# A change to a kernel

A Trainium2 kernel in raw Bass. Each change is traced through the code before it is run; then its result is given, and at the end why.

## The inputs

The reference program's inputs, by name, type and shape:

~~~text
L0_attn_x: float32 [4, 1024, 256]
L0_attn_miu_x: float32 [1, 1, 256]
L0_attn_lam: float32 [5, 1, 1, 256]
L0_attn_A: float32 [256, 160]
L0_attn_Bp: float32 [5, 32, 256]
L0_attn_td_miu: float32 [1, 1, 256]
L0_attn_tdA: float32 [256, 64]
L0_attn_tdB: float32 [64, 256]
L0_attn_u: float32 [4, 64]
L0_attn_Wk: float32 [256, 256]
L0_attn_Wv: float32 [256, 256]
L0_attn_Wr: float32 [256, 256]
L0_attn_Wo: float32 [256, 256]
L0_attn_Wg1: float32 [256, 160]
L0_attn_Wg2: float32 [160, 256]
L0_attn_gamma: float32 [256]
L0_attn_beta: float32 [256]
L0_ffn_Wr: float32 [256, 8]
L0_ffn_br: float32 [8]
L0_ffn_W1: float32 [8, 256, 512]
L0_ffn_b1: float32 [8, 512]
L0_ffn_W2: float32 [8, 512, 256]
L0_ffn_b2: float32 [8, 256]
~~~

## The kernel

This version passes the check below. Parts that the changes do not touch are left out, as marked.

~~~python
from contextlib import ExitStack
import numpy as np
import concourse.bass as bass
from concourse import mybir
F32 = mybir.dt.float32
F32R = mybir.dt.float32r
I32 = mybir.dt.int32
U32 = mybir.dt.uint32
ALU = mybir.AluOpType
ACT = mybir.ActivationFunctionType
AX = mybir.AxisListType
P = 128
NB, T, C = 4, 1024, 256
TOK = NB * T
CC = C // P
HEAD = 64
H2 = P // HEAD
NT = TOK // P
NCH = T // P
HID, E = 512, 8
HC = HID // P
LORA, NS = 32, 5
GR = NS * LORA
TDR = 64
GROUPS = CC * H2
EPS_LN = 1e-5
EPS_GN = 1e-5 * GROUPS
LEAF = 32
LEVELS = [0, 1, 2, 4, 8, 16]
UB = NB // 2
UN = UB * P
NU = 2 * NCH
FT = (TOK + E * (P - 1)) // P
FPT = FT // (NCH - 1)
MX, TDM, UU, LAM = [CC * n for n in range(4)]
NVEC = LAM + CC * NS
IDN, TRI, ONE = 0, P, 2 * P
NCONST = 3 * P
RANK8 = 0
TILE_AT = RANK8 + E * NT
TILE_NO = TILE_AT + E * NT
IOTA = TILE_NO + FT * (E - 1)
ROW = IOTA + P
SPARE = ROW + NT
NROUTE = SPARE + FT
CODES = NS * TOK
COLS = CC * UN
CHUNK_TOT = sum(COLS // B for B in (1, 2, 4, 8, 16, 32, 64))
NLEV = len(LEVELS)
NPAIR = NLEV + 2
LSTEP = 512 // (CC * UB)
NGROW = 7
NJ = 2 * NB
TC5 = NS * P
CSN, CRN = 64, 64
def seq(u, c):
    return 2 * c + u
def nth(u, c, n):
    return 2 * n + u + 1 if c == 0 else 5 * seq(u, c) + n + 1
def program(nc, io):
    with ExitStack() as ctx:
        def sb(name, shape, dt=F32):
            return ctx.enter_context(nc.sbuf_tensor(name, shape, dt))
# ... lines 64 to 70 left out
        wk, wr, wv, wo = (sb(n, [P, CC, C]) for n in ("wk", "wr", "wv", "wo"))
        wg1 = sb("wg1", [P, CC, GR])
        wg2 = sb("wg2", [P, 2, C])
        vec = sb("vec", [P, NVEC])
        gab = sb("gab", [P, 2, C])
# ... lines 76 to 78 left out
        S = sb("S", [P, 2, UB * CC, P])
# ... lines 80 to 83 left out
        dst_row = sb("dst_row", [P, FT], I32)
        spare = sb("spare", [P, FT])
        prob = sb("prob", [P, NT])
        expert = sb("expert", [1, FT], I32)
        small = sb("small", [P, 96])
        cd = sb("cd", [P, 2, NS, UN])
        mix = sb("mix", [P, 3, CC, UB, P])
        ba = sb("ba", [P, CC, UB, P])
        R = sb("R", [P, 2, CC, UB, P])
        K = sb("K", [P, 2, CC, UB, P])
        D = sb("D", [P, 2, 2 * CC * UN])
        V = sb("V", [P, 2, UB, C])
        tg = sb("tg", [P, 2, 2, UN])
        tw = sb("tw", [TDR, UN])
        AT = sb("AT", [P, 2, H2, CC, UB, P])
        AP_ = sb("AP_", [P, H2, CC, UB, LEAF])
        Ku = sb("Ku", [P, CC, UB, P])
        sq = sb("sq", [P, UB, C])
        yn = sb("yn", [P, UB, C])
        z = sb("z", [P, UB, C])
        Kt, zT = yn, sq
        res = sb("res", [P, 2, UB, C])
        xs = sb("xs", [P, 2, C])
        xsT = sb("xsT", [P, CC, P])
        hs = sb("hs", [P, HID])
# ... lines 109 to 113 left out
        PS = [ctx.enter_context(nc.psum_tensor(f"PS{n}", [P, 512], F32)) for n in range(4)]
        YB = ctx.enter_context(nc.psum_tensor("YB", [P, 1024], F32))
        G = PS[0:2]
        FA, FB = PS[2], PS[3]
        LL = ctx.enter_context(nc.psum_tensor("LL", [P, 1024], F32))
        L = [LL[:, 0:512], LL[:, 512:1024]]
        pairs = LL[:, :].rearrange("p (g n) -> p g n", n=LSTEP)
        Y, BB = YB[:, 0:512], YB[:, 512:1024]
        xn_d = nc.dram_tensor("xn_d", [1 + TOK, C], F32, kind="Internal").ap()
        ys_d = nc.dram_tensor("ys_d", [1 + TOK + FT * P, C], F32, kind="Internal").ap()
        cdh_d = nc.dram_tensor("cdh_d", [LORA, CODES], F32, kind="Internal").ap()
        cdl_d = nc.dram_tensor("cdl_d", [LORA, CODES], F32, kind="Internal").ap()
        at_d = nc.dram_tensor("at_d", [TOK, C], F32, kind="Internal").ap()
        s = {n: ctx.enter_context(nc.semaphore("s_" + n)) for n in (
# ... lines 128 to 130 left out
            "cr0 cr1 "
            "ba mm m x tA tw tB d km k vm v rm r gm tg "
            "ku lev a gr big spread "
            "kT kt y sq S_dec sm S_new gg va gv gy yg ym yb z zt zc om res0 res1 o st0 st1 "
            "xs0 xs1 b20 b21 fxt fx fhm fhc fht fh fym fy ys0 ys1 "
            "fg0 fg1 fg2 fg3 fa0 fa1 fa2 fa3 fs fl out").split()}
        def cvec(col, cc):
            return vec[:, col + cc:col + cc + 1]
        def flat(a):
            return a.rearrange("p b n -> p (b n)")
        def flat4(a):
            return a.rearrange("p c b n -> p (c b n)")
        def heads(a):
            return a.rearrange("p (g i) -> p g i", i=HEAD)
        def bcast(a, n):
            return a.rearrange("p (g o) -> p g o", o=1).broadcast_to([a.shape[0], a.shape[1], n])
        ident = con[:, IDN:IDN + P]
        aT = AT[:, 0].rearrange("p h c b n -> p (h c b n)")
        aT1 = AT[:, 1].rearrange("p h c b n -> p (h c b n)")
        rout = aT1[:, 0:NROUTE]
        xall = w1[:, 0:NT * C].rearrange("p (n c) -> p n c", n=NT)
        xxb = [D[:, u, :].rearrange("p (c n) -> p c n", c=CC) for u in range(2)]
        xtok = w2[:, 0:NT * C].rearrange("p (n c) -> p n c", n=NT)
        codes_f = [t[:, :, :, :, :].rearrange("p u c b n -> p (u c b n)")[:, 0:TC5] for t in (R, K)]
        cdf = cd[:, :, :, :].rearrange("p u s n -> p (u s n)")
        codes_h = [cdf[:, 2 * u * TC5:(2 * u + 1) * TC5] for u in range(2)]
        codes_l = [cdf[:, (2 * u + 1) * TC5:(2 * u + 2) * TC5] for u in range(2)]
        lgs = hs[:, 0:NT * E]
        wA = tg[:, 0, :, :].rearrange("p r n -> p (r n)")[:, 0:CC * GR].rearrange("p (c n) -> p c n", c=CC)
        wrt = hs[:, 256:256 + CC * E].rearrange("p (c n) -> p c n", c=CC)
        braw = mix[:, :, :, :, :].rearrange("p s c b n -> p (s c b n)")[:, 0:NS * C].rearrange("p (s n) -> p s n", s=NS)
        mhalf = small[:, 59:60]
        omx = small[:, 56:58]
        xdr = io["x"].rearrange("(j t p) c -> j p t c", j=NJ, t=4)
        xres = io["x"].rearrange("(u b k p) c -> k u p b c", u=2, b=UB, k=NCH)
        aout = at_d.rearrange("(u b k p) c -> k u p b c", u=2, b=UB, k=NCH)
        adr = at_d.rearrange("(b k p) c -> b p k c", b=NB, p=P)
        odr = io["out"].rearrange("(b k p) c -> b p k c", b=NB, p=P)
        xkr = xn_d[1:1 + TOK, :].rearrange("(j t p) c -> j p t c", j=NJ, t=4)
        ysr = ys_d[1:1 + TOK, :].rearrange("(b k p) c -> b p k c", b=NB, p=P)
        at_row = w1[:, 0:NT * P].rearrange("p (t n) -> p t n", n=P)
# ... lines 172 to 174 left out
        def xrow(j, shift):
            return xnT[:, :, j // 2, 512 * (j % 2) + shift:512 * (j % 2) + shift + 512]
        def moments_of(j):
            h = j % 2
            return (small[:, 64 * h:64 * h + 24].rearrange("p (t k) -> p t k", t=4),
                    small[:, 24 + 12 * h:32 + 12 * h].rearrange("p (t k) -> p t k", t=4),
                    small[:, 32 + 12 * h:36 + 12 * h], small[:, 88 + 4 * h:92 + 4 * h])
        def pair_of(j):
            return G if j % 2 == 0 else [FA, FB]
        def kept(d, j, t):
            return d[:, TC5 * (4 * j + t):TC5 * (4 * j + t + 1)]
        def xunit(u, c, shift):
            return xnT[:, :, UB * u:UB * (u + 1), c * P + shift:c * P + shift + P]
        def mixture(u, c, n):
            if (u, c) == (1, 0):
                return (yn, z, sq)[n % 3][:, :, :].rearrange("p b n -> p (b n)").rearrange("p (c b n) -> p c b n", c=CC, b=UB)
            return mix[:, n % 3, :, :, :]
        def mixed_in(u, c, n, cc):
            return mixture(u, c, n)[:, cc, :, :].rearrange("p b n -> p (b n)")
        def steps(u, c):
            if (u, c) == (1, 0):
                return xs[:, :, :].rearrange("p t c -> p (t c)").rearrange("p (c b n) -> p c b n", c=CC, b=UB)
            return ba[:, :, :, :]
        def totals(u, B):
            at = 0 if B == 1 else sum(COLS // b for b in (1, 2, 4, 8, 16, 32, 64) if b < B)
            return D[:, u, at:at + COLS // B]
        USE = {n: i for i, n in enumerate(("m0", "m1", "tw", "m2", "d", "k", "m3", "v", "m4", "r", "tg"))}
        def bank(u, c, name):
            return [FA, FB][USE[name] % 2] if (u, c) == (1, 0) else G[(USE[name] + u) % 2]
        def setup_done(eng):
            eng.wait_ge(s["sc"], NJ)
            eng.wait_ge(s["hm"], NJ)
            eng.wait_ge(s["h"], NJ)
            eng.wait_ge(s["hi"], NJ)
            eng.wait_ge(s["lo"], NJ)
            eng.wait_ge(s["ls"], 1)
        def tensor_program(pe):
# ... lines 212 to 222 left out
            def ln_logits(j):
                pe.wait_ge(s["tc"], j + 1)
                for t in range(4):
                    n = 4 * j + t
                    for cc in range(CC):
                        i1 = pe.matmul(L[0][:, n * E:(n + 1) * E], xrow(j, 1)[:, cc, t * P:(t + 1) * P], wrt[:, cc, :], start=(cc == 0), stop=(cc == 1))
                i1.then_inc(s["lg"])
# ... lines 230 to 239 left out
            def counts():
                oh = flat(res[:, 0, :, :])[:, 256:512]
                pe.wait_ge(s["step"], 8)
                pe.matmul(FA[:, 0:NT * E], con[:, TRI:TRI + P], oh, start=True, stop=True)
                pe.matmul(FB[:, 0:NT * E], con[:, ONE:ONE + P], oh, start=True, stop=True).then_inc(s["cnt"])
            def rows_of_tiles(g):
                pe.wait_ge(s["slot"], 6)
                pe.wait_ge(s["ohp"], g + 1)
                for t in range(8 * g, 8 * g + 8):
                    i1 = pe.matmul(Y[:, 0:FT], at_row[:, t, :], at_tile[:, t, :], start=(t == 0), stop=(t == NT - 1))
                if g == 3:
                    i1.then_inc(s["inv"])
            def mixed(u, c, n):
                q = seq(u, c)
                if n == 0:
                    pe.wait_ge(s[f"cr{u}"], CRN * (c + 1))
                    if q > 1:
                        pe.wait_ge(s["r"], q)
                    elif q:
                        pe.wait_ge(s["step"], 9)
                elif n == 1:
                    if q > 1:
                        pe.wait_ge(s["tg"], q)
                elif n == 2:
                    pe.wait_ge(s["m"], nth(u, c, 1))
                elif n == 3:
                    pe.wait_ge(s["d"], q + 1)
                else:
                    pe.wait_ge(s["m"], nth(u, c, 3))
                bk = bank(u, c, f"m{n}")
                for cc in range(CC):
                    i1 = pe.matmul(bk[:, cc * UN:(cc + 1) * UN], bst[:, n, cc * P:(cc + 1) * P], cd[:, u, n, :].bitcast(F32R), start=True, stop=True)
                i1.then_inc(s["mm"])
            def decay_down(u, c):
                q = seq(u, c)
                pe.wait_ge(s["x"], nth(u, c, 0))
                pe.wait_ge(s["m"], nth(u, c, 0))
                bk = bank(u, c, "tw")
                for cc in range(CC):
                    i1 = pe.matmul(bk[0:TDR, 0:UN], tdA[:, cc, :], mixed_in(u, c, 0, cc), start=(cc == 0), stop=(cc == 1))
                i1.then_inc(s["tA"])
            def decay_up(u, c):
                q = seq(u, c)
                pe.wait_ge(s["tw"], q + 1)
                bk = bank(u, c, "d")
                for cc in range(CC):
                    i1 = pe.matmul(bk[:, cc * UN:(cc + 1) * UN], tdB[:, cc * P:(cc + 1) * P], tw[:, :], start=True, stop=True)
                i1.then_inc(s["tB"])
            def project(u, c, name, w, n):
                for co in range(CC):
                    for cc in range(CC):
                        i1 = pe.matmul(bank(u, c, name)[:, co * UN:(co + 1) * UN], w[:, cc, co * P:(co + 1) * P], mixed_in(u, c, n, cc), start=(cc == 0), stop=(cc == 1))
                return i1
            def key(u, c):
                q = seq(u, c)
                pe.wait_ge(s["x"], nth(u, c, 1))
                pe.wait_ge(s["m"], nth(u, c, 2))
                project(u, c, "k", wk, 1).then_inc(s["km"])
            def value(u, c):
                q = seq(u, c)
                pe.wait_ge(s["x"], nth(u, c, 2))
                pe.wait_ge(s["k"], q + 1)
                bk = bank(u, c, "v")
                for b in range(UB):
                    for cc in range(CC):
                        i1 = pe.matmul(bk[:, b * C:(b + 1) * C], mixture(u, c, 2)[:, cc, b, :], wv[:, cc, :], start=(cc == 0), stop=(cc == 1))
                i1.then_inc(s["vm"])
            def receptance(u, c):
                q = seq(u, c)
                pe.wait_ge(s["x"], nth(u, c, 3))
                pe.wait_ge(s["v"], q + 1)
                project(u, c, "r", wr, 3).then_inc(s["rm"])
            def gate_down(u, c):
                q = seq(u, c)
                pe.wait_ge(s["x"], nth(u, c, 4))
                pe.wait_ge(s["m"], nth(u, c, 4))
                bk = bank(u, c, "tg")
                for k, (m0, m1) in enumerate(((0, P), (P, GR))):
                    for cc in range(CC):
                        i1 = pe.matmul(bk[0:m1 - m0, k * UN:(k + 1) * UN], wg1[:, cc, m0:m1], mixed_in(u, c, 4, cc), start=(cc == 0), stop=(cc == 1))
                i1.then_inc(s["gm"])
            def level(u, c, li):
                q = seq(u, c)
                if li == 0:
                    pe.wait_ge(s["ku"], q + 1)
                    pe.wait_ge(s["r"], q + 1)
                    if q:
                        pe.wait_ge(s["big"], 2 * q)
                else:
                    pe.wait_ge(s["a"], NLEV * q + li)
                    if li > 1:
                        pe.wait_ge(s["gr"], NGROW * q + li - 1)
                keys = Ku if li == 0 else K[:, u]
                for cc in range(CC):
                    for b in range(UB):
                        for k in range(P // LEAF):
                            at = slice(LEAF * k, LEAF * (k + 1))
                            for h in range(H2):
                                rows = slice(HEAD * h, HEAD * (h + 1))
                                now = R[rows, u, cc, b, at]
                                if li:
                                    B = LEVELS[li]
                                    now = now.rearrange("p (n h t) -> p n h t", h=2, t=B)[:, :, 1, :]
                                i1 = pe.matmul(pairs[at, (h * CC + cc) * UB + b, 0:LEAF if li == 0 else LEAF // 2], keys[rows, cc, b, at], now,
                                               start=True, stop=True, tile_position=(HEAD * h, LEAF * k))
                i1.then_inc(s["lev"])
            def block(u, c, B):
# ... lines 347 to 361 left out
            def key_back(u, c):
                q = seq(u, c)
                pe.wait_ge(s["gr"], NGROW * (q + 1))
                if q:
                    pe.wait_ge(s["o"], q)
                for b in range(UB):
                    for cc in range(CC):
                        i1 = pe.transpose(BB[:, b * C + cc * P:b * C + (cc + 1) * P], K[:, u, cc, b, :], ident)
                i1.then_inc(s["kT"])
            def read_out(u, c, b):
# ... lines 372 to 381 left out
                for cc in range(CC):
                    at = b * C + cc * P
                    pe.matmul(Y[:, at:at + P], R[:, u, cc, b, :], S[:, u, b * CC + cc, :], start=True, stop=False)
                    for h in range(H2):
                        i1 = pe.matmul(Y[:, at + HEAD * h:at + HEAD * (h + 1)], AT[:, u, h, cc, b, :],
                                       V[:, u, b, cc * P + h * HEAD:cc * P + (h + 1) * HEAD], start=False, stop=(h == H2 - 1))
                if b == UB - 1:
                    i1.then_inc(s["y"])
            def state(u, c):
                pe.wait_ge(s["kt"], seq(u, c) + 1)
                for b in range(UB):
                    for cc in range(CC):
                        for h in range(H2):
                            g = b * CC + cc
                            i1 = pe.matmul(BB[HEAD * h:HEAD * (h + 1), g * HEAD:(g + 1) * HEAD],
                                           Kt[:, b, cc * P + HEAD * h:cc * P + HEAD * (h + 1)], V[:, u, b, cc * P + h * HEAD:cc * P + (h + 1) * HEAD],
                                           start=True, stop=True, tile_position=(0, HEAD * h))
                i1.then_inc(s["sm"])
            def gate_up(u, c):
                q = seq(u, c)
                pe.wait_ge(s["tg"], q + 1)
                pe.wait_ge(s["S_new"], q + 1)
                for b in range(UB):
                    pe.matmul(BB[:, b * C:(b + 1) * C], tg[:, u, 0, b * P:(b + 1) * P], wg2[:, 0, :], start=True, stop=False)
                    i1 = pe.matmul(BB[:, b * C:(b + 1) * C], tg[0:GR - P, u, 1, b * P:(b + 1) * P], wg2[0:GR - P, 1, :], start=False, stop=True)
                i1.then_inc(s["gg"])
            def gated_back(u, c):
                pe.wait_ge(s["z"], seq(u, c) + 1)
                for b in range(UB):
                    for cc in range(CC):
                        i1 = pe.transpose(Y[:, b * C + cc * P:b * C + (cc + 1) * P], z[:, b, cc * P:(cc + 1) * P], ident)
                i1.then_inc(s["zt"])
            def output(u, c):
                pe.wait_ge(s["zc"], seq(u, c) + 1)
                for b in range(UB):
                    for cc in range(CC):
                        i1 = pe.matmul(BB[:, b * C:(b + 1) * C], zT[:, b, cc * P:(cc + 1) * P], wo[:, cc, :], start=(cc == 0), stop=(cc == 1))
                i1.then_inc(s["om"])
            number = {}
            def tokens(f):
                pe.wait_ge(s[f"xs{f % 2}"], 16 * (f // 2 + 1))
                if f == 0:
                    pe.wait_ge(s["ex"], 1)
                    pe.wait_ge(s["r"], 2)
                    pe.wait_ge(s["tg"], 2)
                else:
                    pe.wait_ge(s["fh"], f)
                for cc in range(CC):
                    i1 = pe.transpose(FA[:, cc * P:(cc + 1) * P], xs[:, f % 2, cc * P:(cc + 1) * P], ident)
                i1.then_inc(s["fxt"])
                number[f] = pe.value_load(expert[0:1, f:f + 1], min_val=0, max_val=E - 1)
            def hidden(f):
                pe.wait_ge(s["fx"], f + 1)
                if f:
                    pe.wait_ge(s["fy"], f)
                else:
                    pe.wait_ge(s["ew1"], 144)
                for cc in range(CC):
                    i1 = pe.matmul(FB[:, :], xsT[:, cc, :], w1[:, bass.ds(number[f] * (CC * HID) + cc * HID, HID)], start=(cc == 0), stop=(cc == 1))
                i1.then_inc(s["fhm"])
            def hidden_back(f):
                pe.wait_ge(s["fhc"], f + 1)
                for k in range(HC):
                    i1 = pe.transpose(FA[:, k * P:(k + 1) * P], hs[:, k * P:(k + 1) * P], ident)
                i1.then_inc(s["fht"])
            def down(f):
                pe.wait_ge(s["fh"], f + 1)
                if f == 0:
                    pe.wait_ge(s["ew2"], 128)
                for k in range(HC):
                    i1 = pe.matmul(FB[:, 0:C], hsT[:, k, :], w2[:, bass.ds(number[f] * (HC * C) + k * C, C)], start=(k == 0), stop=(k == HC - 1))
                i1.then_inc(s["fym"])
            for j in range(NJ + 1):
                if j < NJ:
                    ln_transpose(j)
                if j:
                    ln_logits(j - 1)
                    ln_codes(j - 1)
            counts()
            setup_done(pe)
            pe.wait_ge(s["bst"], 1)
            pe.wait_ge(s["w"], 192)
            mixed(0, 0, 0)
            mixed(1, 0, 0)
            mixed(0, 0, 1)
            mixed(1, 0, 1)
            decay_down(0, 0)
            decay_down(1, 0)
            mixed(0, 0, 2)
            decay_up(0, 0)
            rows_of_tiles(0)
            mixed(1, 0, 2)
            decay_up(1, 0)
            key(0, 0)
# ... lines 476 to 612 left out
        def vector_program(dve):
# ... lines 614 to 627 left out
            def normalise(j):
                st, mv, rs, nm = moments_of(j)
                dve.wait_ge(s["rs"], j + 1)
                dve.scalar_tensor_tensor(nm, mv[:, :, 0], -1.0, rs, ALU.mult, ALU.mult).then_inc(s["nm"])
                for t in (2, 3):
                    i1 = dve.tensor_scalar(xtok[:, 4 * j + t, :], xall[:, 4 * j + t, :], mv[:, t, 0:1], rs[:, t:t + 1], ALU.subtract, ALU.mult)
                i1.then_inc(s["xnd"])
            def shifted(j):
                dve.wait_ge(s["tc"], j + 1)
                dve.wait_ge(s["sc"], j + 1)
                for cc in range(CC):
                    i1 = dve.scalar_tensor_tensor(xxb[j % 2][:, cc, :], xrow(j, 0)[:, cc, :], cvec(MX, cc), xxb[j % 2][:, cc, :], ALU.mult, ALU.add)
                i1.then_inc(s["xx"])
            def low_codes(j):
                dve.wait_ge(s["hi"], j + 1)
                if j > 1:
                    dve.wait_ge(s[f"cl{j % 2}"], CSN * (j // 2))
                dve.tensor_tensor(codes_l[j % 2].bitcast(F32R), codes_f[j % 2], codes_h[j % 2], ALU.subtract).then_inc(s["lo"])
            def logits():
                dve.wait_ge(s["lg"], NJ)
                dve.tensor_tensor(Lg, L[0][:, 0:NT * E].rearrange("p (t e) -> p t e", e=E),
                                  brr[:, :].rearrange("p (o e) -> p o e", o=1).broadcast_to([P, NT, E]), ALU.add).then_inc(s["ls"])
            def weights():
                dve.wait_ge(s["c2"], 80)
                dve.tensor_copy(bst[:, :, :], braw).then_inc(s["step"])
                dve.wait_ge(s["step"], 1)
                at = slice(2 * LORA, 4 * LORA)
                dve.tensor_tensor(bst[at, :, :], braw[at, :, :], bst[at, :, :].bitcast(F32), ALU.subtract).then_inc(s["bst"])
            def centred():
                mwv = small[:, 48:56]
                wv3 = wv[:, :, :].rearrange("p c (h i) -> p (c h) i", i=HEAD)
                dve.wait_ge(s["w"], 192)
                dve.tensor_reduce(mwv, wv3, AX.X, ALU.add).then_inc(s["step"])
                dve.wait_ge(s["step"], 2)
                dve.tensor_scalar(mwv, mwv, 1.0 / HEAD, None, ALU.mult).then_inc(s["step"])
                dve.wait_ge(s["step"], 3)
                dve.tensor_tensor(wv3, wv3, bcast(mwv, HEAD), ALU.subtract).then_inc(s["wvc"])
            def area(n):
                return flat(res[:, n // 2, :, :])[:, 256 * (n % 2):256 * (n % 2) + 256].rearrange("p (t e) -> p t e", e=E)
            ex, oh, pre, tot = (area(n) for n in range(4))
            Lg = lgs.rearrange("p (t e) -> p t e", e=E)
            m1 = small[:, 0:NT]
            tl, en = small[:, 32:40], small[:, 40:48]
            rank8 = rout[:, RANK8:RANK8 + NT * E].rearrange("p (t e) -> p t e", e=E)
            def step(n, i1):
                i1.then_inc(s["step"])
                dve.wait_ge(s["step"], n)
            def probabilities():
                dve.wait_ge(s["ls"], 1)
                step(4, dve.tensor_reduce(m1, Lg, AX.X, ALU.max))
                dve.tensor_tensor(ex, Lg, bcast(m1, E), ALU.subtract).then_inc(s["step"])
                dve.wait_ge(s["exp"], 1)
                step(6, dve.tensor_reduce(m1, ex, AX.X, ALU.add))
                dve.reciprocal(m1, m1).then_inc(s["step"])
                dve.wait_ge(s["step"], 7)
                dve.tensor_tensor(ex, ex, bcast(m1, E), ALU.mult).then_inc(s["ve"])
                dve.wait_ge(s["ve"], NJ + 1)
                dve.tensor_reduce(prob[:, :], ex, AX.X, ALU.max).then_inc(s["ve"])
# ... lines 686 to 690 left out
                dve.wait_ge(s["ve"], NJ + 4)
                dve.tensor_reduce(m1, oh, AX.X, ALU.max).then_inc(s["ve"])
                dve.wait_ge(s["ve"], NJ + 5)
                dve.tensor_tensor(oh, rank8, bcast(m1, E), ALU.is_equal).then_inc(s["step"])
            def totals_of_tiles():
                dve.wait_ge(s["cnt"], 1)
                dve.tensor_copy(pre, FA[:, 0:NT * E].rearrange("p (t e) -> p t e", e=E))
                step(9, dve.tensor_copy(tot, FB[:, 0:NT * E].rearrange("p (t e) -> p t e", e=E)))
                for e in range(E):
                    i1 = dve.tensor_tensor_scan(ex[:, :, e], tot[:, :, e], tot[:, :, e], 0.0, ALU.add, ALU.bypass)
                step(10, i1)
            def tiles_of_experts():
                cnt = ex[:, NT - 1, :]
                cmp = lgs.rearrange("p (e j) -> p e j", e=E)
                tile_at = rout[:, TILE_AT:TILE_AT + E * NT].rearrange("p (e j) -> p e j", e=E)
                step(11, dve.tensor_tensor(cmp, bcast(cnt, NT), tile_at, ALU.is_gt))
                step(12, dve.tensor_reduce(tl, cmp, AX.X, ALU.add))
                step(13, dve.tensor_tensor_scan(en, tl, tl, 0.0, ALU.add, ALU.bypass))
                step(14, dve.tensor_tensor(tl, en, tl, ALU.subtract))
                step(15, dve.tensor_scalar(tl, tl, float(P), None, ALU.mult))
            def places():
                step(16, dve.tensor_tensor(pre, pre, ex, ALU.add))
                step(17, dve.tensor_tensor(pre, pre, tot, ALU.subtract))
                step(18, dve.tensor_tensor(pre, pre, tl.rearrange("p (o e) -> p o e", o=1).broadcast_to([P, NT, E]), ALU.add))
            def slots():
                step(19, dve.tensor_tensor(pre, pre, oh, ALU.mult))
                step(20, dve.tensor_reduce(m1, pre, AX.X, ALU.add))
                dve.tensor_copy(slot[:, :], m1).then_inc(s["slot"])
            def places_of_tiles():
                dve.wait_ge(s["slot"], 1)
# ... lines 721 to 730 left out
            def at_rows(g):
                iota = rout[:, IOTA:IOTA + P].rearrange("p (o n) -> p o n", o=1).broadcast_to([P, 8, P])
                dve.tensor_tensor(at_row[:, 8 * g:8 * g + 8, :], iota, bcast(placef[:, 1, 8 * g:8 * g + 8], P), ALU.is_equal).then_inc(s["ohp"])
            def rows_of_tiles():
                dve.wait_ge(s["inv"], 1)
                dve.tensor_copy(src_row[:, :], Y[:, 0:FT]).then_inc(s["srow"])
                dve.scalar_tensor_tensor(spare[:, :], Y[:, 0:FT], 0.0, rout[:, SPARE:SPARE + FT], ALU.is_equal, ALU.mult).then_inc(s["drow"])
                dve.wait_ge(s["drow"], 1)
                dve.tensor_tensor(dst_row[:, :], spare[:, :], Y[:, 0:FT], ALU.add).then_inc(s["drow"])
            def experts_of_tiles():
                tno = rout[0:1, TILE_NO:TILE_NO + FT * (E - 1)].rearrange("p (j e) -> p j e", e=E - 1)
                w2c = flat(res[0:1, 1, :, :])[:, 0:FT * (E - 1)].rearrange("p (j e) -> p j e", e=E - 1)
                ef = small[0:1, 0:FT]
                dve.wait_ge(s["slot"], 1)
                step(21, dve.tensor_tensor(w2c, tno, en[0:1, 0:E - 1].rearrange("p (o e) -> p o e", o=1).broadcast_to([1, FT, E - 1]), ALU.is_ge))
                step(22, dve.tensor_reduce(ef, w2c, AX.X, ALU.add))
                dve.tensor_copy(expert[:, :], ef).then_inc(s["ex"])
            def difference(u, c):
                q = seq(u, c)
                dve.tensor_tensor(steps(u, c), xunit(u, c, 0), xunit(u, c, 1), ALU.subtract).then_inc(s["ba"])
            def mixed(u, c, n):
                q = seq(u, c)
                dve.wait_ge(s["mm"], nth(u, c, n))
                dve.wait_ge(s["ba"], q + 1)
                if n == 0:
                    if q > 1:
                        dve.wait_ge(s["rm"], q)
                elif n == 1:
                    if q > 1:
                        dve.wait_ge(s["gm"], q)
                elif n == 2:
                    if q > 1:
                        dve.wait_ge(s["vm"], q)
                elif n == 3:
                    dve.wait_ge(s["tA"], q + 1)
                else:
                    dve.wait_ge(s["km"], q + 1)
                bk = bank(u, c, f"m{n}")
                for cc in range(CC):
                    i1 = dve.scalar_tensor_tensor(
                        mixed_in(u, c, n, cc), bk[:, cc * UN:(cc + 1) * UN], cvec(LAM + CC * n, cc),
                        steps(u, c)[:, cc, :, :].rearrange("p b n -> p (b n)"), ALU.add, ALU.mult)
                i1.then_inc(s["m"])
            def added(u, c, n):
                dve.wait_ge(s["m"], nth(u, c, n))
                buf = mixture(u, c, n)
                dve.tensor_tensor(buf, buf, xunit(u, c, 1), ALU.add).then_inc(s["x"])
            def key(u, c):
                q = seq(u, c)
                dve.wait_ge(s["km"], q + 1)
                dve.wait_ge(s["d"], q + 1)
                if q > 1:
                    dve.wait_ge(s["kT"], q - 1)
                dve.scalar_tensor_tensor(flat4(K[:, u]), D[:, u, 0:COLS], 1.0, bank(u, c, "k")[:, :], ALU.min, ALU.mult).then_inc(s["k"])
            def level(u, c, li):
                q = seq(u, c)
                dve.wait_ge(s["lev"], NPAIR * q + li + 1)
                if li:
                    dve.wait_ge(s["a"], NLEV * q + li)
                elif q:
                    dve.wait_ge(s["spread"], q)
                to = AP_[:, :, :, :, :].rearrange("p h c b n -> p (h c b) n")
                if li == 0:
                    m = msk[:, 0:1, :].broadcast_to([P, GROUPS * UB, LEAF])
                    dve.copy_predicated(to, m, pairs[:, :, 0:LEAF]).then_inc(s["a"])
                else:
                    B = LEVELS[li]
                    n = LEAF // (2 * B)
                    to = to.rearrange("p g (n h t) -> p g n h t", h=2, t=B)[:, :, :, 1, :]
                    m = msk[:, li, 0:LEAF // 2].rearrange("p (o n t) -> p o n t", o=1, t=B).broadcast_to([P, GROUPS * UB, n, B])
                    dve.copy_predicated(to, m, pairs[:, :, 0:LEAF // 2].rearrange("p g (n t) -> p g n t", t=B)).then_inc(s["a"])
# ... lines 802 to 818 left out
            def levels(u, c, *of):
                for li in of:
                    level(u, c, li)
                    if li:
                        grow(u, c, LEVELS[li], li - 1)
# ... lines 824 to 834 left out
            def add_state(u, c):
                q = seq(u, c)
                dve.wait_ge(s["sm"], q + 1)
                dve.wait_ge(s["S_dec"], q + 1)
                for h in range(H2):
                    rows = slice(HEAD * h, HEAD * (h + 1))
                    Sh = S[rows, u, :, HEAD * h:HEAD * (h + 1)]
                    i1 = dve.tensor_tensor(Sh, Sh, heads(BB[rows, 0:UB * CC * HEAD]), ALU.add)
                i1.then_inc(s["S_new"])
            def variance(u, c):
                q = seq(u, c)
                dve.wait_ge(s["sq"], q + 1)
                dve.tensor_reduce(gv, heads(flat(sq)), AX.X, ALU.add).then_inc(s["va"])
                dve.wait_ge(s["va"], q + 1)
                dve.tensor_scalar(gv, gv, 1.0 / HEAD, EPS_GN, ALU.mult, ALU.add).then_inc(s["gv"])
            def normed(u, c):
                q = seq(u, c)
                dve.wait_ge(s["gy"], q + 1)
                dve.wait_ge(s["sm"], q + 1)
                dve.tensor_tensor(heads(flat(yn)), heads(Y[:, :]), bcast(gy, HEAD), ALU.mult).then_inc(s["yg"])
            def affine(u, c):
                q = seq(u, c)
                dve.wait_ge(s["yg"], q + 1)
                dve.tensor_tensor(yn[:, :, :], yn[:, :, :], gab[:, 0:1, :].broadcast_to([P, UB, C]), ALU.mult).then_inc(s["ym"])
                dve.wait_ge(s["ym"], q + 1)
                dve.tensor_tensor(yn[:, :, :], yn[:, :, :], gab[:, 1:2, :].broadcast_to([P, UB, C]), ALU.add).then_inc(s["yb"])
            def gated(u, c):
                q = seq(u, c)
                dve.wait_ge(s["gg"], q + 1)
                dve.wait_ge(s["yb"], q + 1)
                dve.tensor_tensor(flat(z), flat(yn), BB[:, :], ALU.mult).then_inc(s["z"])
            def out(u, c):
                dve.wait_ge(s["om"], seq(u, c) + 1)
                dve.wait_ge(s[f"res{u}"], 16 * (c + 1))
                r2 = flat(res[:, u, :, :])
                dve.tensor_tensor(r2, r2, BB[:, :], ALU.add).then_inc(s["o"])
            def expert_out(f):
                dve.wait_ge(s["fym"], f + 1)
                dve.wait_ge(s[f"b2{f % 2}"], 16 * (f // 2 + 1))
                if f > 1:
                    dve.wait_ge(s[f"ys{f % 2}"], 16 * (f // 2))
                dve.tensor_tensor(ys[:, f % 2, :], FB[:, 0:C], b2t[:, f % 2, :], ALU.add).then_inc(s["fy"])
            def sums(b, ks):
                dve.wait_ge(s[f"fa{b}"], 16)
                dve.wait_ge(s[f"fg{b}"], 16)
                for k in ks:
                    n = b * NCH + k
                    i1 = dve.scalar_tensor_tensor(fa[:, b, k, :], fg[:, b, k, :], prob[:, n:n + 1], fa[:, b, k, :], ALU.mult, ALU.add)
                return i1
# ... lines 884 to 1044 left out
        def scalar_program(act):
            def normalise(j):
                st, mv, rs, nm = moments_of(j)
                act.wait_ge(s["nm"], j + 1)
                for t in range(2):
                    i1 = act.activation(xtok[:, 4 * j + t, :], xall[:, 4 * j + t, :], ACT.Identity, bias=nm[:, t:t + 1], scale=rs[:, t:t + 1])
                i1.then_inc(s["xna"])
# ... lines 1052 to 1061 left out
            def codes(j):
                act.wait_ge(s["hm"], j + 1)
                if j > 1:
                    act.wait_ge(s["lo"], j - 1)
                act.activation(codes_f[j % 2].rearrange("p (t g) -> p t g", g=NS), YB[:, 0:TC5].rearrange("p (g t) -> p t g", g=NS), ACT.Tanh).then_inc(s["h"])
                act.wait_ge(s["h"], j + 1)
                if j > 1:
                    act.wait_ge(s[f"ch{j % 2}"], CSN * (j // 2))
                act.activation(codes_h[j % 2].bitcast(F32R), codes_f[j % 2], ACT.Copy).then_inc(s["hi"])
            def exponentials():
                ex = flat(res[:, 0, :, :])[:, 0:256]
                act.wait_ge(s["step"], 5)
                act.activation(ex, ex, ACT.Exp).then_inc(s["exp"])
            def decay_down(u, c):
                q = seq(u, c)
                act.wait_ge(s["tA"], q + 1)
                if q:
                    act.wait_ge(s["tB"], q)
                act.activation(tw[:, :], bank(u, c, "tw")[0:TDR, 0:UN], ACT.Tanh).then_inc(s["tw"])
            def decay(u, c):
                q = seq(u, c)
                act.wait_ge(s["tB"], q + 1)
                if q > 1:
                    act.wait_ge(s["gr"], NGROW * (q - 2) + 1)
                for cc in range(CC):
                    i1 = act.activation(D[:, u, cc * UN:(cc + 1) * UN], bank(u, c, "d")[:, cc * UN:(cc + 1) * UN], ACT.Exp, bias=cvec(TDM, cc))
                i1.then_inc(s["d"])
            def value(u, c):
                q = seq(u, c)
                act.wait_ge(s["vm"], q + 1)
                if q > 1:
                    act.wait_ge(s["sm"], q - 1)
                act.activation(flat(V[:, u, :, :]), bank(u, c, "v")[:, :], ACT.Copy).then_inc(s["v"])
            def receptance(u, c):
                q = seq(u, c)
                act.wait_ge(s["rm"], q + 1)
                if q > 1:
                    act.wait_ge(s["y"], q - 1)
                act.activation(flat4(R[:, u]), bank(u, c, "r")[:, :], ACT.Copy).then_inc(s["r"])
            def gate_down(u, c):
                q = seq(u, c)
                act.wait_ge(s["gm"], q + 1)
                if q > 1:
                    act.wait_ge(s["gg"], q - 1)
                for k, rows in enumerate((P, GR - P)):
                    i1 = act.activation(tg[0:rows, u, k, :], bank(u, c, "tg")[0:rows, k * UN:(k + 1) * UN], ACT.Tanh)
                i1.then_inc(s["tg"])
            def bonus(u, c):
                q = seq(u, c)
                act.wait_ge(s["k"], q + 1)
                if q:
                    act.wait_ge(s["lev"], NPAIR * (q - 1) + 1)
                for cc in range(CC):
                    i1 = act.activation(Ku[:, cc, :, :].rearrange("p b n -> p (b n)"), K[:, u, cc, :, :].rearrange("p b n -> p (b n)"),
                                        ACT.Copy, scale=cvec(UU, cc))
                i1.then_inc(s["ku"])
            def block(u, c, B):
                q = seq(u, c)
                act.wait_ge(s["lev"], NPAIR * q + NLEV + (1 if B == 32 else 2))
                if q > 1:
                    act.wait_ge(s["y"], q - 1)
                for s0 in range(0, P, 2 * B):
                    i1 = act.activation(AT[s0:s0 + B, u, :, :, :, s0 + B:s0 + 2 * B].rearrange("p h c b n -> p (h c b) n"),
                                        pairs[s0:s0 + B, :, 0:B], ACT.Copy)
                i1.then_inc(s["big"])
            def spread(u, c):
                act.wait_ge(s["a"], NLEV * (seq(u, c) + 1))
                for k in range(P // LEAF):
                    at = slice(LEAF * k, LEAF * (k + 1))
                    i1 = act.activation(AT[at, u, :, :, :, at].rearrange("p h c b n -> p (h c b) n"),
                                        AP_[at, :, :, :, :].rearrange("p h c b n -> p (h c b) n"), ACT.Copy)
                i1.then_inc(s["spread"])
            def key_back(u, c):
                q = seq(u, c)
                act.wait_ge(s["kT"], q + 1)
                if q:
                    act.wait_ge(s["z"], q)
                else:
                    act.wait_ge(s["gm"], 2)
                act.activation(flat(Kt), BB[:, :], ACT.Copy).then_inc(s["kt"])
            def squares(u, c):
                q = seq(u, c)
                act.wait_ge(s["y"], q + 1)
                if q:
                    act.wait_ge(s["om"], q)
                act.activation(flat(sq), Y[:, :], ACT.Square).then_inc(s["sq"])
            def gated_back(u, c):
                act.wait_ge(s["zt"], seq(u, c) + 1)
                act.activation(flat(zT), Y[:, :], ACT.Copy).then_inc(s["zc"])
            number = {}
            def tokens(f):
                act.wait_ge(s["fxt"], f + 1)
                if f:
                    act.wait_ge(s["fhm"], f)
                act.activation(xsT[:, :, :].rearrange("p c n -> p (c n)"), FA[:, 0:C], ACT.Copy).then_inc(s["fx"])
                number[f] = act.value_load(expert[0:1, f:f + 1], min_val=0, max_val=E - 1)
            def hidden(f):
                act.wait_ge(s["fhm"], f + 1)
                if f:
                    act.wait_ge(s["fht"], f)
                act.activation(hs[:, :], FB[:, :], ACT.Copy).then_inc(s["fhc"])
            def rectified(f):
                act.wait_ge(s["fht"], f + 1)
                if f:
                    act.wait_ge(s["fym"], f)
                for k in range(HC):
                    i1 = act.activation(hsT[:, k, :], FA[:, k * P:(k + 1) * P], ACT.Relu, bias=b1c[:, bass.ds(number[f] * HC + k, 1)])
                i1.then_inc(s["fh"])
            for dst, src in ((con[:, :], io["con"]), (vec[:, :], io["vec"]), (brr[:, :], io["br"].partition_broadcast(P)),
                             (wrt, io["Wr"].rearrange("(c p) n -> p c n", p=P)),
                             (wA, io["A"].rearrange("(c p) n -> p c n", p=P))):
                act.dma_start(dst, src).then_inc(s["c1"], 16)
            for q in range(4):
                act.dma_start(braw[LORA * q:LORA * (q + 1), :, :], io["Bp"].rearrange("s r c -> r s c")).then_inc(s["c2"], 16)
            act.dma_start(rout, io["rout"]).then_inc(s["c2"], 16)
            act.wait_ge(s["c1"], 80)
            act.wait_ge(s["omx"], 1)
            for j in range(NJ + 2):
                if j < NJ:
                    normalise(j)
                if j > 1:
                    codes(j - 2)
                if j < NJ:
                    columns(j)
            j = NJ - 1
            act.wait_ge(s["hi"], NJ)
            for t in range(4):
                act.dma_start(kept(cdh_d, j, t), codes_h[j % 2][LORA * t:LORA * (t + 1), :]).then_inc(s[f"ch{j % 2}"], 16)
            setup_done(act)
            exponentials()
            act.wait_ge(s["w"], 192)
            decay_down(0, 0)
            decay_down(1, 0)
            decay(0, 0)
            decay(1, 0)
            bonus(0, 0)
            act.wait_ge(s["bst"], 1)
            value(0, 0)
            receptance(0, 0)
            value(1, 0)
            receptance(1, 0)
            gate_down(0, 0)
            gate_down(1, 0)
# ... lines 1205 to 1276 left out
            def inverse_deviation(j):
                rs = moments_of(j)[2]
                pool.wait_ge(s["ve"], j + 1)
                pool.tensor_tensor(rs, rs, mhalf[:, 0:1].broadcast_to([P, 4]), ALU.pow).then_inc(s["rs"])
            def difference(u, c):
                pool.wait_ge(s["m"], nth(u, c, 0) - 1)
                pool.tensor_tensor(ba[:, :, :, :], xunit(u, c, 0), xunit(u, c, 1), ALU.subtract).then_inc(s["ba"])
            def deviation(u, c):
                pool.wait_ge(s["gv"], seq(u, c) + 1)
                pool.tensor_tensor(gy, gv, mhalf[:, 0:1].broadcast_to([P, UB * GROUPS]), ALU.pow).then_inc(s["gy"])
            def tokens(f):
                if f == 0:
                    pool.wait_ge(s["srow"], 1)
                    pool.wait_ge(s["xk"], 16 * (NJ + 1))
                if f > 1:
                    pool.wait_ge(s["fxt"], f - 1)
                else:
                    pool.wait_ge(s["m"], nth(1, 0, 4))
                pool.indirect_dma_start(xs[:, f % 2, :], None, xn_d, bass.IndirectOffsetOnAxis(src_row[:, f:f + 1], 0)).then_inc(s[f"xs{f % 2}"], 16)
            def expert_rows(f):
                if f == 0:
                    pool.wait_ge(s["drow"], 2)
                pool.wait_ge(s["fy"], f + 1)
                pool.indirect_dma_start(ys_d, bass.IndirectOffsetOnAxis(dst_row[:, f:f + 1], 0), ys[:, f % 2, :], None).then_inc(s[f"ys{f % 2}"], 16)
            def affine(u, c):
                q = seq(u, c)
                pool.wait_ge(s["yg"], q + 1)
                pool.tensor_tensor(yn[:, :, :], yn[:, :, :], gab[:, 0:1, :].broadcast_to([P, UB, C]), ALU.mult).then_inc(s["ym"])
                pool.wait_ge(s["ym"], q + 1)
                pool.tensor_tensor(yn[:, :, :], yn[:, :, :], gab[:, 1:2, :].broadcast_to([P, UB, C]), ALU.add).then_inc(s["yb"])
# ... lines 1307 to 1350 left out
        def sync_program(sp):
            def load(j):
                sp.dma_start(xall[:, 4 * j:4 * j + 4, :], xdr[j, :, :, :]).then_inc(s[f"x{j}"], 16)
            def keep_codes(j):
                if j < NJ - 1:
                    sp.wait_ge(s["hi"], j + 1)
                    for t in range(4):
                        sp.dma_start(kept(cdh_d, j, t), codes_h[j % 2][LORA * t:LORA * (t + 1), :]).then_inc(s[f"ch{j % 2}"], 16)
                sp.wait_ge(s["lo"], j + 1)
                for t in range(4):
                    sp.dma_start(kept(cdl_d, j, t), codes_l[j % 2][LORA * t:LORA * (t + 1), :]).then_inc(s[f"cl{j % 2}"], 16)
            def codes(u, c):
                q = seq(u, c)
                if c:
                    sp.wait_ge(s["mm"], nth(u, c - 1, 4))
                for k in range(4):
                    src = (cdl_d if k % 2 else cdh_d).rearrange("r (s b t) -> r s b t", s=NS, b=NB)
                    sp.dma_start(cd[LORA * k:LORA * (k + 1), u, :, :].rearrange("r s (b n) -> r s b n", b=UB),
                                 src[:, :, UB * u:UB * (u + 1), c * P:(c + 1) * P]).then_inc(s[f"cr{u}"], 16)
            def rows(u, c):
                if c:
                    sp.wait_ge(s[f"st{u}"], 16 * c)
                sp.dma_start(res[:, u, :, :], xres[c, u, :, :, :]).then_inc(s[f"res{u}"], 16)
            def store(u, c):
                sp.wait_ge(s["o"], seq(u, c) + 1)
                sp.dma_start(aout[c, u, :, :, :], res[:, u, :, :]).then_inc(s[f"st{u}"], 16)
            def bias(f):
                if f > 1:
                    sp.wait_ge(s["fy"], f - 1)
                e = sp.value_load(expert[0:1, f:f + 1], min_val=0, max_val=E - 1)
                sp.dma_start(b2t[:, f % 2, :], io["b2"][bass.ds(e * C, C)].partition_broadcast(P)).then_inc(s[f"b2{f % 2}"], 16)
            sp.wait_ge(s["z_pool"], 2)
            for j in range(NJ):
                load(j)
            for dst, src in (
                    (tdA[:, :, :], io["tdA"].rearrange("(c p) n -> p c n", p=P)), (tdB[:, :], io["tdB"]),
                    (wk[:, :, :], io["WkT"].rearrange("(c p) n -> p c n", p=P)),
                    (wv[:, :, :], io["WvT"].rearrange("(c p) n -> p c n", p=P)),
                    (wr[:, :, :], io["WrT"].rearrange("(c p) n -> p c n", p=P)),
                    (wg1[:, :, :], io["Wg1"].rearrange("(c p) n -> p c n", p=P)),
                    (wo[:, :, :], io["WoT"].rearrange("(c p) n -> p c n", p=P)),
                    (wg2[:, 0, :], io["Wg2"][0:P, :]), (wg2[0:GR - P, 1, :], io["Wg2"][P:GR, :]),
                    (gab[:, 0, :], io["gamma"].partition_broadcast(P)), (gab[:, 1, :], io["beta"].partition_broadcast(P)),
                    (msk[:, :, :], io["msk"])):
                sp.dma_start(dst, src).then_inc(s["w"], 16)
            sp.dma_start(xn_d[0:1, :], hsT[0:1, 0:CC, :]).then_inc(s["xk"], 16)
            for j in range(NJ):
                sp.wait_ge(s["xna"], j + 1)
                sp.wait_ge(s["xnd"], j + 1)
                sp.dma_start(xkr[j, :, :, :], xtok[:, 4 * j:4 * j + 4, :]).then_inc(s["xk"], 16)
                keep_codes(j)
            for u in range(2):
                sp.wait_ge(s[f"ch{u}"], CSN * NB)
                sp.wait_ge(s[f"cl{u}"], CSN * NB)
            codes(0, 0)
            codes(1, 0)
            sp.dma_start(b1c[:, :], io["b1c"]).then_inc(s["ew1"], 16)
            sp.wait_ge(s["xk"], 16 * (NJ + 1))
            sp.wait_ge(s["tr"], NJ)
            for e in range(E):
                sp.dma_start(w2[:, e * HC * C:(e + 1) * HC * C].rearrange("p (c n) -> p c n", c=HC),
                             io["W2"][e].rearrange("(c p) n -> p c n", p=P)).then_inc(s["ew2"], 16)
            sp.wait_ge(s["inv"], 1)
            for e in range(E):
                sp.dma_start(w1[:, e * CC * HID:(e + 1) * CC * HID].rearrange("p (c n) -> p c n", c=CC),
                             io["W1"][e].rearrange("(c p) n -> p c n", p=P)).then_inc(s["ew1"], 16)
            codes(0, 1)
            sp.wait_ge(s["ex"], 1)
            for c in range(NCH - 1):
                f = FPT * c
                rows(0, c)
                bias(f)
                bias(f + 1)
# ... lines 1424 to 1461 left out
def constants():
# ... lines 1463 to 1468 left out
    rout[:, RANK8:RANK8 + NT * E] = np.tile(E - np.arange(E), NT)
    rout[:, TILE_AT:TILE_AT + E * NT] = np.tile(P * np.arange(NT), E)
# ... lines 1471 to 1477 left out
        at = (s == t) if B == 0 else (s // (2 * B) == t // (2 * B)) & (s % (2 * B) < B) & (t % (2 * B) >= B)
        msk[:, n, 0:LEAF if B == 0 else LEAF // 2] = at if B == 0 else at.reshape(P, -1, 2, B)[:, :, 1].reshape(P, LEAF // 2)
    return con, rout, msk
def kernel(**inp):
# ... lines 1482 to 1497 left out
    io = {k: nc.dram_tensor(f"in_{k}", v.shape, mybir.dt.from_np(v.dtype), kind="ExternalInput").ap()
          for k, v in arrays.items()}
    io["out"] = nc.dram_tensor("out", (TOK, C), F32, kind="ExternalOutput").ap()
# ... lines 1501 to 1504 left out
~~~

## The check

Each version is built for the chip and then run in the instruction-level simulator with its race detector on. The run must end, and the outputs must be finite and agree with the reference within bounds. A version can fail by a data race, a semaphore race, a deadlock, NaN or inf, wrong values, a read of memory that it has not written, or a refusal by the build. The simulator fills memory that was never written with NaN and refuses most reads of bytes that still belong to an earlier tile. The race detector takes semaphore waits and drains, with what follows from them, as order. Queue order serves between TensorE's matmuls and transposes, except in the row-tile case below; on another engine it does not order a compute instruction's write after an earlier compute instruction's read, whatever the distance. It also counts as data races, when nothing orders them, two engines on one PSUM bank and 32-partition quadrant, reads included; two matmuls from different row tiles of one tiling mode into one bank and quadrant; and two Pool instructions in which different Q7 cores both read or both write the same 16 partitions, the cores being counted from each operand's start partition. A wait on an engine's compute instruction covers its earlier compute instructions. Most reads of SBUF or PSUM bytes last written under another tensor's name are refused, padding included.

## Change 1, to the kernel above

~~~diff
--- before.py
+++ after.py
@@ -29,6 +29,7 @@
 LEVELS = [0, 1, 2, 4, 8, 16]
 UB = NB // 2
 UN = UB * P
+QT = P // 4
 NU = 2 * NCH
 FT = (TOK + E * (P - 1)) // P
 FPT = FT // (NCH - 1)
@@ -93,7 +94,7 @@
         K = sb("K", [P, 2, CC, UB, P])
         D = sb("D", [P, 2, 2 * CC * UN])
         V = sb("V", [P, 2, UB, C])
-        tg = sb("tg", [P, 2, 2, UN])
+        tg = sb("tg", [P, 2, UN + UB * QT])
         tw = sb("tw", [TDR, UN])
         AT = sb("AT", [P, 2, H2, CC, UB, P])
         AP_ = sb("AP_", [P, H2, CC, UB, LEAF])
@@ -156,7 +157,7 @@
         codes_h = [cdf[:, 2 * u * TC5:(2 * u + 1) * TC5] for u in range(2)]
         codes_l = [cdf[:, (2 * u + 1) * TC5:(2 * u + 2) * TC5] for u in range(2)]
         lgs = hs[:, 0:NT * E]
-        wA = tg[:, 0, :, :].rearrange("p r n -> p (r n)")[:, 0:CC * GR].rearrange("p (c n) -> p c n", c=CC)
+        wA = tg[:, 0, 0:CC * GR].rearrange("p (c n) -> p c n", c=CC)
         wrt = hs[:, 256:256 + CC * E].rearrange("p (c n) -> p c n", c=CC)
         braw = mix[:, :, :, :, :].rearrange("p s c b n -> p (s c b n)")[:, 0:NS * C].rearrange("p (s n) -> p s n", s=NS)
         mhalf = small[:, 59:60]
@@ -314,9 +315,12 @@
                 pe.wait_ge(s["x"], nth(u, c, 4))
                 pe.wait_ge(s["m"], nth(u, c, 4))
                 bk = bank(u, c, "tg")
-                for k, (m0, m1) in enumerate(((0, P), (P, GR))):
-                    for cc in range(CC):
-                        i1 = pe.matmul(bk[0:m1 - m0, k * UN:(k + 1) * UN], wg1[:, cc, m0:m1], mixed_in(u, c, 4, cc), start=(cc == 0), stop=(cc == 1))
+                for cc in range(CC):
+                    pe.matmul(bk[:, 0:UN], wg1[:, cc, 0:P], mixed_in(u, c, 4, cc), start=(cc == 0), stop=(cc == 1))
+                for cc in range(CC):
+                    for g in range(4):
+                        i1 = pe.matmul(bk[LORA * g:LORA * (g + 1), UN:UN + UB * QT], wg1[:, cc, P:GR], mixture(u, c, 4)[:, cc, :, QT * g:QT * (g + 1)],
+                                       start=(cc == 0), stop=(cc == 1), tile_position=(0, LORA * g))
                 i1.then_inc(s["gm"])
             def level(u, c, li):
                 q = seq(u, c)
@@ -402,8 +406,12 @@
                 pe.wait_ge(s["tg"], q + 1)
                 pe.wait_ge(s["S_new"], q + 1)
                 for b in range(UB):
-                    pe.matmul(BB[:, b * C:(b + 1) * C], tg[:, u, 0, b * P:(b + 1) * P], wg2[:, 0, :], start=True, stop=False)
-                    i1 = pe.matmul(BB[:, b * C:(b + 1) * C], tg[0:GR - P, u, 1, b * P:(b + 1) * P], wg2[0:GR - P, 1, :], start=False, stop=True)
+                    pe.matmul(BB[:, b * C:(b + 1) * C], tg[:, u, b * P:(b + 1) * P], wg2[:, 0, :], start=(b == 0), stop=False)
+                for b in range(UB):
+                    for g in range(4):
+                        at = slice(QT * g, QT * (g + 1))
+                        i1 = pe.matmul(BB[at, b * C:(b + 1) * C], tg[at, u, UN + QT * b:UN + QT * (b + 1)], wg2[at, 1, :],
+                                       start=False, stop=(b == UB - 1), tile_position=(QT * g, QT * g))
                 i1.then_inc(s["gg"])
             def gated_back(u, c):
                 pe.wait_ge(s["z"], seq(u, c) + 1)
@@ -460,7 +468,7 @@
             counts()
             setup_done(pe)
             pe.wait_ge(s["bst"], 1)
-            pe.wait_ge(s["w"], 192)
+            pe.wait_ge(s["w"], 240)
             mixed(0, 0, 0)
             mixed(1, 0, 0)
             mixed(0, 0, 1)
@@ -656,7 +664,7 @@
             def centred():
                 mwv = small[:, 48:56]
                 wv3 = wv[:, :, :].rearrange("p c (h i) -> p (c h) i", i=HEAD)
-                dve.wait_ge(s["w"], 192)
+                dve.wait_ge(s["w"], 240)
                 dve.tensor_reduce(mwv, wv3, AX.X, ALU.add).then_inc(s["step"])
                 dve.wait_ge(s["step"], 2)
                 dve.tensor_scalar(mwv, mwv, 1.0 / HEAD, None, ALU.mult).then_inc(s["step"])
@@ -1103,9 +1111,7 @@
                 act.wait_ge(s["gm"], q + 1)
                 if q > 1:
                     act.wait_ge(s["gg"], q - 1)
-                for k, rows in enumerate((P, GR - P)):
-                    i1 = act.activation(tg[0:rows, u, k, :], bank(u, c, "tg")[0:rows, k * UN:(k + 1) * UN], ACT.Tanh)
-                i1.then_inc(s["tg"])
+                act.activation(tg[:, u, :], bank(u, c, "tg")[:, 0:UN + UB * QT], ACT.Tanh).then_inc(s["tg"])
             def bonus(u, c):
                 q = seq(u, c)
                 act.wait_ge(s["k"], q + 1)
@@ -1189,7 +1195,7 @@
                 act.dma_start(kept(cdh_d, j, t), codes_h[j % 2][LORA * t:LORA * (t + 1), :]).then_inc(s[f"ch{j % 2}"], 16)
             setup_done(act)
             exponentials()
-            act.wait_ge(s["w"], 192)
+            act.wait_ge(s["w"], 240)
             decay_down(0, 0)
             decay_down(1, 0)
             decay(0, 0)
@@ -1389,7 +1395,7 @@
                     (wr[:, :, :], io["WrT"].rearrange("(c p) n -> p c n", p=P)),
                     (wg1[:, :, :], io["Wg1"].rearrange("(c p) n -> p c n", p=P)),
                     (wo[:, :, :], io["WoT"].rearrange("(c p) n -> p c n", p=P)),
-                    (wg2[:, 0, :], io["Wg2"][0:P, :]), (wg2[0:GR - P, 1, :], io["Wg2"][P:GR, :]),
+                    (wg2[:, 0, :], io["Wg2"][0:P, :]), *((wg2[LORA * g:LORA * (g + 1), 1, :], io["Wg2"][P:GR, :]) for g in range(4)),
                     (gab[:, 0, :], io["gamma"].partition_broadcast(P)), (gab[:, 1, :], io["beta"].partition_broadcast(P)),
                     (msk[:, :, :], io["msk"])):
                 sp.dma_start(dst, src).then_inc(s["w"], 16)
~~~

### Trace

1. The hunks, in order.
 - `QT = P // 4` is a new constant, 32.
 - `tg` goes from `[P, 2, 2, UN]` (1024 columns) to `[P, 2, UN + UB * QT]` (2 x 320).
 - `wA` becomes `tg[:, 0, 0:CC * GR]`.
 - PE `gate_down`: the remaining 32 ranks go through four column tiles into `bk[32g:32g+32, 256:320]`.
 - PE `gate_up`: BB gets two full matmuls, then eight 32x32 tiles. The start and stop flags change.
 - The waits on `s["w"]` in PE, DVE and ACT go from 192 to 240.
 - ACT `gate_down` becomes one Tanh over 128 x 320.
 - Sync: `wg2[:, 1, :]` is filled by four DMAs, one per 32 partitions.

2. Sizes. UB=2, P=128, UN=256, UB*QT=64, so each `tg[:, u, :]` has 320 columns. GR = 5*32 = 160 and CC*GR = 320, so `wA` fills `tg[:, 0, :]` exactly and stays out of `tg[:, 1, :]`. SBUF use shrinks. `wA` is still loaded by the `c1` DMAs under the name `tg`. The readers in `ln_codes` are left out, but they use the same `[p, c, n]` view. The first overwrite is ACT's `gate_down(0, 0)` behind `s["gm"]` >= 1. That increment comes from a PE matmul issued after the setup matmuls, and the Trainium skill's TensorE page says matmuls complete in program order. Closed.

3. PE `gate_down`, shapes. For g=0: output `bk[0:32, 256:320]`, weights `wg1[:, cc, 128:160]` of [128, 32], moving `mixture(u, c, 4)[:, cc, :, 0:32]` of [128, 2, 32], 64 columns. For g=3: output partitions 96:128, tokens 96:128 of each batch. Does a 3-D moving operand fit a 2-D output? `level` sends an `[64, n, B]` moving view into a 16-column output, so counts suffice. Column 256 + 32b + t on partition 32g + r then holds rank r of token 32g + t in batch b. For (u, c) = (1, 0) the view is `z` rearranged to the same four dims, so the slice holds there too.

4. Do the start flags in `gate_down` destroy a sum? The full pair writes columns 0:256 and ends at cc=1 before any column tile. At cc=0 tiles g=0..3 use start=True, and each clears the bits of the bank only in its own quadrant g. At cc=1 each adds onto columns whose bits are set in that quadrant. The cleared bits over columns 0:256 belong to finished sums, and the data stay. No later matmul without start adds there before a new start. All four tiles have row position 0 and K=128, so they are column tiles of one row tile in separate quadrants. `state` already uses K=128 with a column position. Values come out right.

5. Bank reuse around `gate_down`. For q=2 (u=0, c=1), "m4" is use 8 and "tg" is use 10, both `G[0]`. `pe.wait_ge(s["m"], nth(u, c, 4))` has DVE's read of m4 finished before PE writes. The later `mixed` waits on `s["r"]` and `s["tg"]`, and `tg` is still incremented once per call. The new extent, 0:320, lies inside the old bank and its old 512 columns.

6. ACT `gate_down`. It reads `[:, 0:320]`. Is every byte written by this call? Columns 0:256 on 128 partitions come from the full pair, and 256:320 on quadrants 0..3 from g=0..3. The increment sits on g=3 at cc=1, the last matmul, so the wait on `gm` covers all of them. The write is [P, 320] into [P, 320]. For reuse, `act.wait_ge(s["gg"], q - 1)` at q=2 needs gg >= 1, which is `gate_up` of q=0, the earlier reader of `tg[:, 0]`. At q=3 it needs gg >= 2, the reader of `tg[:, 1]`. Both match.

7. `wg2` and the count. The old list had 12 entries: tdA, tdB, wk, wv, wr, wg1, wo, wg2 twice, gab twice, msk; 12*16 = 192. Now there are 15, and 15*16 = 240. All three visible waits ask for 240, the full total, so no partial count stands for a given DMA. The destinations `wg2[0:32, 1]` to `wg2[96:128, 1]` are disjoint, each filled from `Wg2[128:160, :]` of [32, 256]. Partitions 32:128, never loaded before, now have a writer. Pool's `affine` reads `gab` after `yg`, which follows DVE's wait for 240. Any wait on `w` in left-out lines cannot be judged.

8. PE `gate_up`, operands. For b=0, g=1: output `BB[32:64, 0:256]`, weights `tg[32:64, u, 256:288]`, moving `wg2[32:64, 1, :]`, tile position (32, 32). K=32 and M=32 with matching start partitions. For b=1, g=3: `BB[96:128, 256:512]`, `tg[96:128, u, 288:320]`, position (96, 96). By step 3 those weights hold ranks by tokens 96:128 of batch 1, which are the output rows. The Trainium skill's TensorE page allows row and column positions 0/32/64/96 that match the start partitions. The arithmetic equals the old second matmul.

9. `gate_up`, written-bits. BB is the second bank of YB. The full matmul for b=0 has start=True and clears the whole bank on all quadrants, then sets columns 0:256. For b=1 start is False: columns 256:512 have clear bits, so it overwrites whatever `state` left in 0:256 or an earlier use left above. Would a second start have hurt? It is absent, so batch 0 keeps its bits. All eight tiles use start=False on set bits and add. This is the skill's PSUM idiom of starting only on the first matmul in the bank.

10. Does any group stay open? Tiles with b=0 have stop=False; for b=1 each quadrant gets stop=True. Columns 0:256 carry no stop of their own. The skill's PSUM page says `last_mm` has no observable effect. `read_out` already stops only over the h=1 half of a group opened wider, so the stop need not cover every column.

11. Row tiles: do two meet in one bank and quadrant? Row tile 0 writes only quadrant 0, tile 32 only quadrant 1, tile 64 only 2, tile 96 only 3. Within one tile b=0 precedes b=1 on the same rows. That meets the check's bank-and-quadrant rule.

12. Is the full matmul ordered before tile (96, 96), which adds to its output? The full one uses rows 0:128, which include the tile's rows, so the two are not separate row tiles of one tiling mode. The old code also mixed K=128 and K=32 matmuls into BB, though only on row 0; here rows 32, 64 and 96 are new. Queue order serves if overlapping rows count as one tile. This is the least certain point, but no printed rule is broken.

13. Neighbours on BB. Before: `pe.wait_ge(s["S_new"], q + 1)` puts DVE's read of the state sums first. After: DVE `gated` waits for `gg` on the last tile, and `output` waits for `zc`, which follows `z`. In-order completion makes that last tile cover the other rows.

14. Weighing. Layout, bits, counts and reuse all close. The riskiest new access is the accumulation of tiles (32g, 32g) onto the full matmul in BB. It is closed by `BB[at, ...]` with `tile_position=(QT * g, QT * g)`, which keeps each row tile in its own quadrant, behind full-array matmuls on the same queue. The remaining doubt lies in that mix of tiling modes and in left-out users of `tg` or `w`. The forecast is a pass.

Verdict before the run: it passes the check (chance of passing: 82 in 100).

### Result

The version passed the check. It also gave the right result on a Trainium2 chip.

## Why change 1 passed

A near version failed with a data race:

~~~text
PsumBankConflict: PSUM bank conflict (core 0): PE WRITE(YB) and the earlier PE WRITE(YB) both use PSUM bank 5, partitions 0-31, and nothing orders them: the earlier instruction is PE instruction #961 and engine PE is only synchronized with PE instructions through #920. PSUM collision: two Tensor Engine matmuls from different row tiles (stationary operands at SBUF partitions 0 and 64, tiling mode 32x64) write the same PSUM bank quadrant (partitions 0-63 and 0-63) without ordering. The PE array runs different row tiles of one tiling mode concurrently; on trn2 this is NRT error 1004 (PSUM_COLLISION) at 4 or more fp32 columns per matmul and silently wrong sums at 1-2 columns.
[cut]
~~~

From that version to this one (the hunks that bear on the fault; 2 others are left out):

~~~diff
--- before.py
+++ after.py
@@ -30,5 +30,5 @@
 UB = NB // 2
 UN = UB * P
-QT = UN // 4
+QT = P // 4
 NU = 2 * NCH
 FT = (TOK + E * (P - 1)) // P
@@ -320,5 +320,5 @@
                 for cc in range(CC):
                     for g in range(4):
-                        i1 = pe.matmul(bk[LORA * g:LORA * (g + 1), UN:UN + QT], wg1[:, cc, P:GR], mixed_in(u, c, 4, cc)[:, QT * g:QT * (g + 1)],
+                        i1 = pe.matmul(bk[LORA * g:LORA * (g + 1), UN:UN + UB * QT], wg1[:, cc, P:GR], mixture(u, c, 4)[:, cc, :, QT * g:QT * (g + 1)],
                                        start=(cc == 0), stop=(cc == 1), tile_position=(0, LORA * g))
                 i1.then_inc(s["gm"])
@@ -408,8 +408,9 @@
                 for b in range(UB):
                     pe.matmul(BB[:, b * C:(b + 1) * C], tg[:, u, b * P:(b + 1) * P], wg2[:, 0, :], start=(b == 0), stop=False)
-                for g in range(4):
-                    b, at = g // 2, slice(QT * (g % 2), QT * (g % 2 + 1))
-                    i1 = pe.matmul(BB[at, b * C:(b + 1) * C], tg[LORA * g:LORA * (g + 1), u, UN:UN + QT], wg2[LORA * g:LORA * (g + 1), 1, :],
-                                   start=False, stop=True, tile_position=(LORA * g, QT * (g % 2)))
+                for b in range(UB):
+                    for g in range(4):
+                        at = slice(QT * g, QT * (g + 1))
+                        i1 = pe.matmul(BB[at, b * C:(b + 1) * C], tg[at, u, UN + QT * b:UN + QT * (b + 1)], wg2[at, 1, :],
+                                       start=False, stop=(b == UB - 1), tile_position=(QT * g, QT * g))
                 i1.then_inc(s["gg"])
             def gated_back(u, c):
~~~

The place most easily broken is `gate_up`, where tiles with different row positions all add into the one bank `BB`. The line that keeps it right is `BB[at, b * C:(b + 1) * C]` with `tile_position=(QT * g, QT * g)` and `QT = P // 4` = 32. Row tiles 0, 32, 64 and 96 write quadrants 0, 1, 2 and 3, one each. For both `b` a given quadrant meets only its own row tile. `gate_down` feeds this by placing tokens 32g to 32g+31 of both batches on partitions 32g to 32g+31.

The near version had `QT = UN // 4` = 64 and `tile_position=(LORA * g, QT * (g % 2))`. There g=0 and g=2 used row tiles 0 and 64, and both wrote `BB[0:64]`, one in columns 0:256 and the other in 256:512. The message gives row tiles at partitions 0 and 64, mode 32x64 and partitions 0-63, so this is very likely the pair, though it prints no source lines. Disjoint columns do not help.

The deciding rule is in the message and in the Trainium skill's PSUM page: two row tiles of one tiling mode may not write one bank and quadrant unordered. Queue order does not serve there. The near version on a chip: not run.

The bits also hold: `start=(b == 0)` clears the bank once, and every tile adds with `start=False`.

The trace in hindsight. The forecast was right. Step 11 decided it: each row tile keeps to its own quadrant, the very property the near version lacked. Steps 3 and 8 support it by tying the token slices to the output rows. One sentence of step 9 is wrong in detail: the b=1 matmul writes only columns 256:512, and it is the b=0 matmul with start=True that overwrites what `state` left in 0:256; the conclusion of the step stands. Step 12 rested partly on a guess about full-array matmuls followed by small tiles on the same rows; the simulator passed that mix, and the chip run gave the right result, which shows no harm there without proving the rule. Step 10's doubt about stop flags is settled in the same way. Step 2 leaned on left-out users of `wA`, and step 7 on the unprinted call of `centred`; the pass found nothing wrong with them.

To carry over. When a small-K matmul is split into row tiles that accumulate in one PSUM bank, list each tile's row position beside its output quadrant. Two different row positions of one tiling mode on one quadrant are a collision even in disjoint columns, unless something beyond queue order orders them.
